# A change to a kernel

A Trainium2 kernel in Tile for eight cores. Each change is traced through the code before it is run; then its result is given, and at the end why.

## The reference

~~~python
import numpy as np
import jax
import jax.numpy as jnp
def _softmax(x, axis=-1):
    return jax.nn.softmax(x, axis=axis)
def _gelu(x):
    return jax.nn.gelu(x, approximate=True)
def _silu(x):
    return jax.nn.silu(x)
def _sigmoid(x):
    return jax.nn.sigmoid(x)
def _layernorm(x, axis=-1, eps=1e-05):
    m = jnp.mean(x, axis=axis, keepdims=True)
    v = jnp.var(x, axis=axis, keepdims=True)
    return (x - m) / jnp.sqrt(v + eps)
def _scatter_add(tgt, idx, src, axis=0):
    return tgt.at[idx].add(src)
def _segment_sum(src, seg, n):
    return jax.ops.segment_sum(src, seg, n)
kernel_name = 'mk_rec_standalone_d1_rec_r8_53cfa7'
def setup_float32(seed: int=0):
    np.random.seed(seed)
    _w = jnp.asarray
    def _rec_inputs():
        import jax
        import jax.numpy as jnp
        _rk = jax.random.key(0)
        r_x = -0.000392918 + 0.999932 * jax.random.normal(jax.random.fold_in(_rk, 1), (2048, 32, 64), jnp.float32)
        return r_x
    r_x = _rec_inputs()
    def _L0_rec_setup():
        import jax, jax.numpy as jnp
        import numpy as np
        BATCH = 1024
        NUM_FIELDS = 32
        EMBED_DIM = 64
        NUM_IX = NUM_FIELDS * (NUM_FIELDS - 1) // 2
        key = jax.random.key(0)
        kx, kk = jax.random.split(key)
        x = jax.random.normal(kx, (BATCH, NUM_FIELDS, EMBED_DIM), dtype=jnp.float32)
        fan = EMBED_DIM + EMBED_DIM
        limit = float(np.sqrt(6.0 / fan))
        kernel = jax.random.uniform(kk, (EMBED_DIM, NUM_IX, EMBED_DIM), dtype=jnp.float32, minval=-limit, maxval=limit)
        return {'x': x, 'kernel': kernel}
    _L0_rec_all = _L0_rec_setup()
    _L0_rec_in = {k: v for k, v in _L0_rec_all.items() if k in ('kernel',)}
    del _L0_rec_all
    return {'r_x': r_x, 'L0_rec_kernel': _L0_rec_in['kernel']}
def reference_float32(r_x, L0_rec_kernel):
    import jax
    import jax.numpy as jnp
    def _L0_rec_ref(x, kernel):
        import jax, jax.numpy as jnp
        import numpy as np
        BATCH = 1024
        NUM_FIELDS = 32
        EMBED_DIM = 64
        NUM_IX = NUM_FIELDS * (NUM_FIELDS - 1) // 2
        num_fields = x.shape[1]
        row, col = np.triu_indices(num_fields, k=1)
        p = x[:, row]
        q = x[:, col]
        out = jnp.einsum('bni,oni,bno->bn', p, kernel, q)
        return out
    y = _L0_rec_ref(r_x, L0_rec_kernel)
    return y
_drawn_inputs = setup_float32
def setup_float32(seed=0):
    import zlib
    import numpy as np
    out = dict(_drawn_inputs(seed))
    spreads = {}
    factors = {}
    for name, (base, spread) in spreads.items():
        noise = np.random.default_rng([zlib.crc32(name.encode()), seed]).standard_normal(out[name].shape)
        drawn = base * np.exp(spread * noise) if base else spread * noise
        out[name] = jnp.asarray(drawn.astype(out[name].dtype))
    for name, factor in factors.items():
        out[name] = (out[name] * factor).astype(out[name].dtype)
    return out
def setup_inputs():
    return {k: jnp.asarray(v).astype(jnp.bfloat16) for k, v in setup_float32(0).items()}
def reference(**inputs):
    out = reference_float32(**{k: v.astype(jnp.float32) for k, v in inputs.items()})
    return jax.tree.map(lambda v: v.astype(jnp.bfloat16), out)
~~~

## The kernel

This version passes the check below.

~~~python
import concourse.bass as bass
import concourse.tile as tile
from concourse import mybir
from concourse.masks import make_identity
from concourse.replica_groups import get_cc_xor_peer_info
F, E, B = 32, 64, 256
NIX = F * (F - 1) // 2
BF = mybir.dt.bfloat16
FP = mybir.dt.float32
MUL = mybir.AluOpType.mult
ET = mybir.EngineType
CHUNKS = [(13, 12, 14, 15, 9, 8, 7, 6), (3, 2, 1, 0), (5, 4), (11, 10)]
XP = ((0, 8), (8, 12), (12, 14), (14, 16))
HEAD = [[(13, 1), (13, 2)], [(12, 2), (12, 3)], [(12, 1), (14, 1)]]
def n0(r):
    return r * (F - 1) - r * (r - 1) // 2
def nof(r, c):
    return n0(r) + c - r - 1
def input_shard_spec():
    return {"r_x": (("core_a", "core_b", "hbm"), None, None)}
class Group:
    def __init__(self, ci):
        self.ci = ci
        self.cells = {}
        self.diag = False
def plan_chunk(ci, ks):
    ds = sorted({k // 2 for k in ks})
    last = ci == len(CHUNKS) - 1
    def group(tiles):
        g = Group(ci)
        for jj, (k, j) in enumerate(tiles):
            for h in range(2):
                g.cells[(h, jj)] = ("p", k, 2 * k + 2 * j + h)
        return g
    head = [[group(t)] for t in HEAD] if ci == 0 else []
    quads, lones, twos, ones = [], [], [], []
    for k in ks[4:] if ci == 0 else ks:
        t = [(k, j) for j in range(1, 16 - k)]
        if ci == 0:
            t.sort(reverse=True)
        while len(t) >= 4:
            quads.append([group(t[0:2]), group(t[2:4])])
            t = t[4:]
        if len(t) >= 2:
            twos.append(t[:2])
            t = t[2:]
        ones += t
        if len(twos) == 2:
            lo, hi = sorted(twos)
            twos = []
            quads.append([group([lo[0], hi[0]]), group([lo[1], hi[1]])])
    lones += [group(t) for t in twos]
    ones.sort(key=lambda t: ks.index(t[0]))
    lones += [group(sorted(ones[i:i + 2])) for i in range(0, len(ones), 2)]
    g = Group(ci)
    g.diag = True
    for i, d in enumerate(ds):
        g.cells[(i // 2, i % 2)] = ("d", d, None)
    lones.insert(0 if last else len(lones), g)
    items = head + quads + [[q] for q in lones]
    groups = [q for it in items for q in it]
    segs, w, col = [], 0, {}
    for d in ds:
        lo, hi = n0(4 * d), n0(4 * d + 4)
        if segs and segs[-1][1] == lo:
            segs[-1] = (segs[-1][0], hi, segs[-1][2])
        else:
            segs.append((lo, hi, w))
        for n in range(lo, hi):
            col[n] = w + n - lo
        w += hi - lo
    return groups, col, w, segs, items
UNITS = """
0 1 3 5 56 62 17 16 18 41+39 21 13 20 46 33 35+31 25+30 34 45 40+38 32 19+22 43 14+15 36 24 44 12+9 37 49 10
57 27+29 47 54+52 58 53+51 42 7+8 6 61 23 63 59+60 64 4 48+50 11 55 26+28 2
"""
ORDER = """
m0 c0 t12 m1 k12 t8 x0 k8 m2 c1 x1 M3 c2 m4 r1 x2 c4 x50 m8 c8 M5 m6 m7 p45 x3 r3 x45 t4 c6 m10 r2 x39 c7 c10
m11 k4 t0 m9 x38 c11 c9 m12 k0 M17 x47 m15 c12 r8 c15 r6 r7 m14 p27 x6 M16 c14 m19 x27 c19 p30 r9 r12 r4 x7
m23 c23 x23 M18 m13 c13 m24 r5 c24 p25 x8 r11 x41 r0 m22 M21 m30 c22 c30 r14 x11 p25 x10 m25 c25 M20 x21 m29
r23 r22 c29 m27 r21 p30 x12 r18 m28 c27 M33 r13 x16 c28 m34 c34 r25 p17 r10 x14 m26 r15 M45 m38 c26 c38 r16
r17 m37 r33 r19 m40 x32 p17 x18 c37 c40 x49 r45 M32 x28 m42 r26 r20 m39 r29 r34 c42 r27 m46 p37 x20 c39 M43 o0
x19 c46 m41 c41 r32 r30 m31 p9 x22 r40 c31 x13 r38 m35 x9 M36 r37 m48 p37 r41 c35 r39 m50 c48 r28 r46 c50 x24
M44 x15 m53 r43 r24 m56 c53 p46 x26 x46 m51 M49 c56 r42 c51 m55 p4 c55 r44 x29 r36 x36 m57 M47 r35 c57 r31 m54
p4 m52 r49 x33 r48 r50 x31 r47 M58 x48 o1 c54 m62 r51 r57 c52 c62 m59 x35 M61 r53 c59 m60 r58 x34 c60 x5 r52
r55 p43 r54 r56 o2 x40 m64 x43 c64 r62 m63 r61 c63 r59 x42 x44 r60 r63 r64 o3
"""
TR = {12: 2, 8: 4, 4: 4, 0: 4}
def schedule():
    units = [[int(g) for g in u.split("+")] for u in UNITS.split()]
    pooled, ops = {}, []
    for w in ORDER.split():
        op, a = w[0], int(w[1:])
        if op in "mM":
            ops.append(("mm1", a, op == "M"))
        elif op == "p":
            ops.append(("pool", a, pooled.get(a, 0)))
            pooled[a] = pooled.get(a, 0) + 1
        elif op == "x":
            ops.append(("mult", a, pooled.get(a, 0)))
        elif op == "o":
            ops += [("mine", a), ("send", a)]
        else:
            name = {"c": "copy", "r": "red", "t": "tr", "k": "xa"}[op]
            ops.append((name, a, TR[a]) if op in "tk" else (name, a))
    return ops, units
def kernel(tc, ins, outs):
    nc = tc.nc
    x, kern = ins["r_x"], ins["L0_rec_kernel"]
    out = outs[0]
    plans = [plan_chunk(ci, c) for ci, c in enumerate(CHUNKS)]
    xf = x[:, :, :].rearrange("(t p) f e -> t p (f e)", p=128)
    kap = kern[:, :, :]
    with tc.sbuf_pool(name="const", bufs=1) as cp, tc.sbuf_pool(name="st1", bufs=8) as st1, tc.sbuf_pool(name="st2", bufs=4) as st2, tc.sbuf_pool(name="pr1", bufs=16) as pr1, tc.sbuf_pool(name="pr2", bufs=8) as pr2, tc.psum_pool(name="sums", bufs=2) as accp, tc.psum_pool(name="mms", bufs=2) as mms, tc.psum_pool(name="mmd", bufs=1) as mmd:
        xa = cp.tile([128, 16, B], BF, name="xa")
        xd = cp.tile([128, 9, B], BF, name="xd")
        zero = cp.tile([128, 512], BF, name="zero")
        both = cp.tile([128, 2], BF, name="both")
        ident = cp.tile([128, 128], BF, name="ident")
        xn = [cp.tile([128, 2, (b - a) * 128], BF, name=f"xn{a}") for a, b in XP]
        make_identity(nc, ident[:])
        nc.vector.memset(zero[:, 0:128], 0.0)
        nc.vector.memset(zero[:, 128:512], 0.0)
        nc.vector.memset(both[:], 0.0)
        nc.vector.memset(both[0:64, 0:1], 1.0)
        nc.vector.memset(both[64:128, 1:2], 1.0)
        kts = {}
        def load_x(i, eng):
            a, b = XP[i]
            eng.dma_start(xn[i][:], xf[:, :, a * 128:b * 128].rearrange("t p f -> p t f"))
        def load_k(klo, khi, eng=nc.sync):
            nlo, nhi = n0(2 * klo), n0(2 * khi + 2)
            kt = cp.tile([128, nhi - nlo, E], BF, name=f"kt{klo}")
            for k in range(klo, khi + 1):
                kts[k] = (kt, nlo)
            src = bass.AP(kap.tensor, kap.offset + nlo * E, [[0, 2], [NIX * E, 64], [1, (nhi - nlo) * E]])
            eng.dma_start(kt[:].rearrange("p n e -> p (n e)"), src)
        def kw(r, c, h):
            kt, nlo = kts[r // 2]
            return kt[h * 64:h * 64 + 64, nof(r, c) - nlo, :]
        load_x(3, nc.sync)
        load_k(13, 15)
        load_x(2, nc.sync)
        load_k(12, 12)
        load_x(1, nc.sync)
        load_k(9, 9)
        load_k(8, 8)
        load_x(0, nc.sync)
        for k in (7, 6, 3):
            load_k(k, k)
        def load_xd(lo):
            a = lo * 8
            nc.sync.dma_start(xd[0:64, a // 2:a // 2 + 4, :], xa[0:64, a:a + 8:2, :])
            nc.sync.dma_start(xd[64:128, a // 2:a // 2 + 4, :], xa[0:64, a + 1:a + 8:2, :])
        mine = [cp.tile([128, 2, p[2]], BF, name=f"mine{ci}") for ci, p in enumerate(plans)]
        every = [cp.tile([128, 8, 2, p[2]], BF, name=f"every{ci}") for ci, p in enumerate(plans)]
        def transposes(k0, nk, pool, nm):
            tp = pool.tile([128, nk, B], BF, name=nm)
            i = [j for j, (a, b) in enumerate(XP) if a <= k0 < b][0]
            for k in range(nk):
                o = (k0 - XP[i][0] + k) * 128
                for t in range(2):
                    nc.tensor.transpose(tp[:, k, t * 128:t * 128 + 128], xn[i][:, t, o:o + 128], ident[:])
            return tp
        groups = [g for p in plans for g in p[0]]
        plan, units = schedule()
        where = {g: (u, i) for u, m in enumerate(units) for i, g in enumerate(m)}
        ng = len(groups)
        sums = {}
        prod, staged, src = {}, {}, {}
        def mm1(gi, direct):
            g = groups[gi]
            pool, nm = (mmd, "tpd") if direct else (mms, "tps")
            tp = pool.tile([128, 2, 2, B], FP, name=nm)
            src[gi] = tp
            for j in range(2):
                for p in range(2):
                    for h in range(2):
                        it = g.cells.get((h, j))
                        if it is None:
                            continue
                        dst = tp[p * 64:p * 64 + 64, h, j, :]
                        if it[0] == "p":
                            _, k, c = it
                            hs = h * 64
                            lhs = kw(2 * k + p, c, h)
                            rhs = xa[hs:hs + 64, c // 2, :]
                        else:
                            kk = 2 * it[1] + p
                            lhs = kw(2 * kk, 2 * kk + 1, 1)
                            rhs = xa[64:128, kk, :]
                        nc.tensor.matmul(dst, lhs, rhs, start=True, stop=True, skip_group_check=True)
        def partner(g):
            if g.diag:
                d = [it[1] for it in g.cells.values()]
                if len(d) == 4:
                    return xd[:, d[0]:d[0] + 6, :].rearrange("p (h j) b -> p h j b", j=3)[:, :, 0:2, :]
                return xd[:, d[0]:d[0] + len(d), :]
            ks = [g.cells[(0, j)][1] for j in range(len(g.cells) // 2)]
            if len(ks) == 1:
                return xa[:, ks[0]:ks[0] + 1, :].to_broadcast([128, 2, B])
            k0, k1 = ks
            ap = xa[:, k0:k0 + 1, :].to_broadcast([128, 2, B]) if k0 == k1 else xa[:, k0:k1 + 1:k1 - k0, :]
            return ap.unsqueeze(1).to_broadcast([128, 2, 2, B])
        def view(g, t, i=0):
            t = t[:, 2 * i:2 * i + 2]
            if g.diag and len(g.cells) < 4:
                return t.rearrange("p h j b -> p (h j) b")[:, 0:len(g.cells), :]
            if len(g.cells) == 2:
                return t[:, :, 0, :]
            return t
        def buf(d, u, pools, nm):
            if u not in d:
                n = len(units[u])
                d[u] = pools[n - 1].tile([128, 2 * n, 2, B], BF, name=f"{nm}{n}")
            return d[u]
        def stage(gi):
            u, i = where[gi]
            nc.scalar.copy(view(groups[gi], buf(staged, u, (st1, st2), "st"), i), view(groups[gi], src[gi]))
        def mult(u, lo, hi=None, eng=nc.vector):
            g = groups[units[u][0]]
            pr = buf(prod, u, (pr1, pr2), "pr")
            st = staged.get(u, src.get(units[u][0]))
            if g.diag or len(g.cells) < 4:
                return eng.tensor_tensor(view(g, pr), view(g, st), partner(g), op=MUL)
            hi = hi or 2 * len(units[u])
            x = partner(g)[:, 0:1]
            if hi - lo > 1:
                x = x.to_broadcast([128, hi - lo, 2, B])
            return eng.tensor_tensor(pr[:, lo:hi], st[:, lo:hi], x, op=MUL)
        def red(gi):
            g = groups[gi]
            ci = g.ci
            _, col, w, _, _ = plans[ci]
            if ci not in sums:
                sums[ci] = accp.tile([128, 2, 256], FP, name="sums")
                nc.tensor.matmul(sums[ci][:, :, 0:w], zero[:, 0:128], zero[:, 0:2 * w].rearrange("p (t n) -> p t n", t=2), start=True, stop=True, skip_group_check=True)
            u, i = where[gi]
            for (h, j), (kind, k, c) in sorted(g.cells.items()):
                r = (2 * k, 2 * k + 1) if kind == "p" else (4 * k, 4 * k + 2)
                a, b = (col[nof(q, c if kind == "p" else q + 1)] for q in r)
                for t in range(2):
                    nc.tensor.matmul(sums[ci][:, t, a:b + 1:b - a], prod[u][:, 2 * i + h, j, t * 128:t * 128 + 128], both[:], start=False, stop=True, skip_group_check=True)
        def send(cc, ci):
            for arm in tc.SwitchCoreId([ET.Pool, ET.SP], n=256):
                rank = arm.logical % 8
                infos = [get_cc_xor_peer_info(arm.logical % 128 ^ rank ^ r, r, node_id_4=arm.node_id_4) for r in range(1, 8)]
                if rank:
                    i = infos[rank - 1]
                    cc.remote_dma(every[ci][:, rank], mine[ci][:], remote_sem=cc.sems[ci], pid=i.peer_pid, routing_id=i.peer_routing_id, dma_engine_mask=i.peer_dma_mask)
                    continue
                for lo, hi, o in plans[ci][3]:
                    nc.sync.dma_start(out[:B, lo:hi].rearrange("(t p) n -> p t n", p=128), mine[ci][:, :, o:o + hi - lo])
                cc.wait_inc(cc.sems[ci], sum(bin(i.peer_dma_mask).count("1") for i in infos), acquire=[every[ci][:]])
                got = every[ci][:, 1:].rearrange("p r t n -> p (r t) n")
                for lo, hi, o in plans[ci][3]:
                    nc.sync.dma_start(out[B:, lo:hi].rearrange("(r p) n -> p r n", p=128), got[:, :, o:o + hi - lo])
        with tc.collective(replica_groups=[list(range(8))], shared_outs=[e[:] for e in every], sems=len(CHUNKS)) as cc:
            cc.wait_entry_barrier(synchronizes=[])
            with tc.manual_schedule(engines={ET.PE, ET.Activation, ET.DVE, ET.SP, ET.Pool}):
                warm = mmd.tile([128, 2, 512], FP, name="tpd")
                def dummies(n):
                    for i in range(n):
                        nc.tensor.matmul(warm[0:64, 0, 0:127], zero[:, 0:64], zero[:, 0:127], start=True, stop=True, skip_group_check=True)
                dummies(17)
                tt = transposes(14, 2, mms, "tps")
                dummies(5)
                nc.vector.tensor_copy(xa[:, 14:16, :], tt[:])
                pend, prev = {}, None
                for op, *a in plan:
                    if op == "mm1":
                        mm1(*a)
                    elif op == "copy":
                        stage(a[0])
                    elif op == "mult":
                        prev = mult(*a)
                    elif op == "pool":
                        ins = mult(a[0], a[1], a[1] + 1, nc.gpsimd)
                        if prev is not None:
                            tc.add_manual_dep(ins.ins, prev.ins.name, mybir.DependencyInfo(mybir.DependencyClass.Sync, mybir.DependencyReason.DATA), reason="shared SBUF port")
                    elif op == "send":
                        send(cc, a[0])
                    elif op == "red":
                        red(a[0])
                    elif op == "tr":
                        pend[("x", a[0])] = transposes(a[0], a[1], mmd, "tpd")
                    elif op == "xa":
                        nc.vector.tensor_copy(xa[:, a[0]:a[0] + a[1], :], pend[("x", a[0])][:])
                        if a[0] == 0:
                            load_xd(1)
                            load_xd(0)
                            for k in (2, 1, 0):
                                load_k(k, k)
                            load_k(4, 5)
                            load_k(10, 11)
                    elif op == "mine":
                        eng = nc.vector.tensor_copy if a[0] == len(CHUNKS) - 1 else nc.scalar.copy
                        eng(mine[a[0]][:], sums[a[0]][:, :, 0:plans[a[0]][2]])
~~~

## The check

Each version is built for the chip and then run in the instruction-level simulator with its race detector on. The run must end, and the outputs must be finite and agree with the reference within bounds. A version can fail by a data race, a semaphore race, a deadlock, NaN or inf, wrong values, a read of memory that it has not written, or a refusal by the build. The simulator fills memory that was never written with NaN and refuses most reads of bytes that still belong to an earlier tile. Tile gives a tile its slot at its first write; tiles of one tag take their slots in the order in which the code first writes them, while other ready work may be reordered; a deadlock over slots is found when the kernel is built.

## Change 1, to the kernel above

~~~diff
--- before.py
+++ after.py
@@ -71,19 +71,19 @@
         w += hi - lo
     return groups, col, w, segs, items
 UNITS = """
-0 1 3 5 56 62 17 16 18 41+39 21 13 20 46 33 35+31 25+30 34 45 40+38 32 19+22 43 14+15 36 24 44 12+9 37 49 10
-57 27+29 47 54+52 58 53+51 42 7+8 6 61 23 63 59+60 64 4 48+50 11 55 26+28 2
+0 1 3 6 56 62 17 16 18 39+41 21 13 20 46 33 35+34 28+26 31 42 37+38 44 22+19 32 14+15 36 24 45 12+9 40 49 10
+57 27+29 47 54+52 58 53+51 43 7+8 5 61 23 63 59+60 64 4 48+50 11 55 25+30 2
 """
 ORDER = """
-m0 c0 t12 m1 k12 t8 x0 k8 m2 c1 x1 M3 c2 m4 r1 x2 c4 x50 m8 c8 M5 m6 m7 p45 x3 r3 x45 t4 c6 m10 r2 x39 c7 c10
-m11 k4 t0 m9 x38 c11 c9 m12 k0 M17 x47 m15 c12 r8 c15 r6 r7 m14 p27 x6 M16 c14 m19 x27 c19 p30 r9 r12 r4 x7
-m23 c23 x23 M18 m13 c13 m24 r5 c24 p25 x8 r11 x41 r0 m22 M21 m30 c22 c30 r14 x11 p25 x10 m25 c25 M20 x21 m29
-r23 r22 c29 m27 r21 p30 x12 r18 m28 c27 M33 r13 x16 c28 m34 c34 r25 p17 r10 x14 m26 r15 M45 m38 c26 c38 r16
-r17 m37 r33 r19 m40 x32 p17 x18 c37 c40 x49 r45 M32 x28 m42 r26 r20 m39 r29 r34 c42 r27 m46 p37 x20 c39 M43 o0
-x19 c46 m41 c41 r32 r30 m31 p9 x22 r40 c31 x13 r38 m35 x9 M36 r37 m48 p37 r41 c35 r39 m50 c48 r28 r46 c50 x24
-M44 x15 m53 r43 r24 m56 c53 p46 x26 x46 m51 M49 c56 r42 c51 m55 p4 c55 r44 x29 r36 x36 m57 M47 r35 c57 r31 m54
-p4 m52 r49 x33 r48 r50 x31 r47 M58 x48 o1 c54 m62 r51 r57 c52 c62 m59 x35 M61 r53 c59 m60 r58 x34 c60 x5 r52
-r55 p43 r54 r56 o2 x40 m64 x43 c64 r62 m63 r61 c63 r59 x42 x44 r60 r63 r64 o3
+m0 t12 k12 c0 m1 t8 c1 m2 x0 k8 x1 M3 c2 m4 r1 c4 m8 p45 x2 M6 c8 m5 x50 m7 c5 x3 r3 x45 x39 c7 t4 k4 m10 m11
+r2 c10 t0 m9 x38 k0 c11 m12 x47 M17 c9 c12 r7 r5 m15 r8 m14 p27 x6 x27 M16 c15 p30 m22 c14 r12 r11 x7 r9 c22
+m23 M18 c23 m13 c13 m24 r6 r0 c24 x23 p25 x8 m19 x41 M21 c19 m26 r4 c26 x11 r14 m28 c28 p25 x10 M20 m29 r23
+x21 p30 r19 c29 m27 c27 r21 x12 r18 m30 x16 M33 c30 r10 m31 r28 c31 r13 p17 m25 x14 c25 M42 x32 m38 r16 c38
+r17 r15 m40 r33 r22 p17 x18 m37 M44 x49 c40 x28 m43 r42 c37 r25 r20 m41 c43 r27 r29 r31 c41 p37 x20 o0 m46 M32
+c46 x19 m39 c39 r44 r26 m34 r37 r38 m35 p9 x22 M36 r40 x13 x9 c34 p37 m48 x24 r41 c35 r39 m50 r30 M45 c48 m53
+x15 r32 c50 r46 r24 m56 c53 m51 p46 x26 M49 x46 r43 c56 c51 r45 m55 p4 r34 x29 c55 x36 m57 M47 r36 p4 x33 r35
+c57 m54 m52 r48 o1 r49 c54 x31 c52 x48 r50 M58 x35 m62 r51 r47 r53 c62 m59 x34 M61 r57 m60 r54 c59 c60 x5 r55
+p43 r56 r58 r52 o2 m64 x40 m63 r62 x43 c64 r61 c63 r59 x42 r60 x44 r63 r64 o3
 """
 TR = {12: 2, 8: 4, 4: 4, 0: 4}
 def schedule():
@@ -115,15 +115,21 @@
         xa = cp.tile([128, 16, B], BF, name="xa")
         xd = cp.tile([128, 9, B], BF, name="xd")
         zero = cp.tile([128, 512], BF, name="zero")
-        both = cp.tile([128, 2], BF, name="both")
+        pairs = cp.tile([128, 2], BF, name="pairs")
+        spread = {}
         ident = cp.tile([128, 128], BF, name="ident")
         xn = [cp.tile([128, 2, (b - a) * 128], BF, name=f"xn{a}") for a, b in XP]
         make_identity(nc, ident[:])
         nc.vector.memset(zero[:, 0:128], 0.0)
         nc.vector.memset(zero[:, 128:512], 0.0)
-        nc.vector.memset(both[:], 0.0)
-        nc.vector.memset(both[0:64, 0:1], 1.0)
-        nc.vector.memset(both[64:128, 1:2], 1.0)
+        nc.vector.memset(pairs[:], 0.0)
+        nc.vector.memset(pairs[0:64, 0:1], 1.0)
+        nc.vector.memset(pairs[64:128, 1:2], 1.0)
+        for k in (13, 12, 14, 15, 9, 8, 7, 6, 3, 2, 1, 0, 5, 4, 11, 10):
+            spread[k] = cp.tile([128, 63 - 2 * k], BF, name=f"spread{k}")
+            nc.gpsimd.memset(spread[k][:], 0.0)
+            nc.gpsimd.memset(spread[k][0:64, 0:1], 1.0)
+            nc.gpsimd.memset(spread[k][64:128, 62 - 2 * k:63 - 2 * k], 1.0)
         kts = {}
         def load_x(i, eng):
             a, b = XP[i]
@@ -237,10 +243,14 @@
                 nc.tensor.matmul(sums[ci][:, :, 0:w], zero[:, 0:128], zero[:, 0:2 * w].rearrange("p (t n) -> p t n", t=2), start=True, stop=True, skip_group_check=True)
             u, i = where[gi]
             for (h, j), (kind, k, c) in sorted(g.cells.items()):
-                r = (2 * k, 2 * k + 1) if kind == "p" else (4 * k, 4 * k + 2)
-                a, b = (col[nof(q, c if kind == "p" else q + 1)] for q in r)
                 for t in range(2):
-                    nc.tensor.matmul(sums[ci][:, t, a:b + 1:b - a], prod[u][:, 2 * i + h, j, t * 128:t * 128 + 128], both[:], start=False, stop=True, skip_group_check=True)
+                    wt = prod[u][:, 2 * i + h, j, t * 128:t * 128 + 128]
+                    if kind == "p":
+                        a = col[nof(2 * k, c)]
+                        nc.tensor.matmul(sums[ci][:, t, a:a + 63 - 2 * k], wt, spread[k][:], start=False, stop=True, skip_group_check=True)
+                    else:
+                        a, b = col[n0(4 * k)], col[n0(4 * k + 2)]
+                        nc.tensor.matmul(sums[ci][:, t, a:b + 1:b - a], wt, pairs[:], start=False, stop=True, skip_group_check=True)
         def send(cc, ci):
             for arm in tc.SwitchCoreId([ET.Pool, ET.SP], n=256):
                 rank = arm.logical % 8
~~~

### Trace

1. The hunks in order.
 - `UNITS` and `ORDER`: regroups which groups share a staged or product tile, and reorders PE, ScalarE, VectorE and Pool work. Touches tags `tps`, `tpd`, `st1/st2`, `pr1/pr2`, `sums`.
 - Constants: `both` becomes `pairs`, and sixteen `spread{k}` tiles of shape [128, 63-2k] are set by `nc.gpsimd.memset`.
 - `red`: pair cells now write a contiguous range `a:a + 63 - 2 * k` of `sums` with `spread[k]`. Diagonal cells keep the stepped pair of columns with `pairs`.

2. Are the units legal? Group numbers follow from `plan_chunk`. Chunk 0 holds 0..18: head 0-2; k=9 gives 3,4; k=8 gives 5,6; mixed (8,9) gives 7,8; k=7 gives 9-12; k=6 gives 13-16; lone 17; diagonal 18. Chunk 1 holds 19..46: k=3 19-24, k=2 25-30, k=1 31-36, k=0 37-42, mixed 43,44, lone 45, diagonal 46. Chunk 2 holds 47..58 and chunk 3 holds 59..64. A two-group unit uses the partner of its first group, so both members need the same k pattern. `39+41` is k=0, `35+34` k=1, `28+26` k=2, `22+19` k=3, `14+15` k=6, `12+9` k=7, `25+30` and `27+29` k=2, `7+8` share (8,9). The others are 37+38, 54+52, 53+51, 59+60 and 48+50, each in one k. Every group appears once, so this closes.

3. Does `ORDER` deadlock over PSUM slots? `tps` has two slots, `tpd` one. First trips: `tt` takes one `tps` slot and is copied out before the plan. `m0`, `c0`, `m1`, `c1`, `m2` then never exceed two. `t12` is drained by `k12` before `t8`, `t8` by `k8` before `M3`, `M3` by `x2` before `M6`, `M6` by `x3` before `t4`, `t4` by `k4` before `t0`, and `t0` by `k0` before `M17`. Middle: `m37 M44 x49 c40 x28 m43 r42 c37 r25 r20 m41` has 37 and 43 live, and `c37` precedes `m41`. `M44` follows `x18`, which drains direct group 42. Late: `m54 m52` follows `c57`, and `c54`, `c52` precede `m62`; `M58` follows `x33`, `M61` follows `x35`. This closes.

4. Data order: k=7 first appears at `m10 m11`, after `k4`. Loads for k=2,1,0, 4-5 and 10-11 are issued at `k0`, before `m30`, `m28`, `m26` and the rest, so no `kts` lookup is early. `M18`, the first diagonal, follows `k0` and thus `load_xd`.

5. Reductions and `sums` slots: chunk 0's last reductions `r17 r15` come before `o0`. Chunk 1's 28 reductions end with `r35` before `o1`. `r48` opens chunk 2's tile while chunk 1 is live, which uses the slot that `o0` released. `r62` opens chunk 3 after `o1`. Two buffers suffice. `p30`, `p25`, `p17`, `p37` and `p4` each occur twice and fill both rows of a single-group unit without an `x`. `p9`, `p27`, `p45`, `p46` and `p43` fill row 0 and the later `x` fills the remainder, because `mult` gets `lo` from the count. Staging and product tiles are released by later `x`, `p` and `r` entries with few live at once: before `r6 r0`, the long-held `pr1` units include 0, 45 and 3, under the 16 buffers. This closes.

6. SBUF space: the sixteen spreads have 768 columns in all, 1536 bytes per partition plus padding. Existing tiles come to about 103,648 bytes of constants and 98,304 of rings, roughly 201,950 in total against about 212,800 usable. Even with padding the growth fits by several KiB.

7. Are the spread tiles fully written? `memset(spread[k][:], 0.0)` covers all 128 partitions, then two one-column memsets put 1.0 at column 0 for partitions 0-63 and at column 62-2k for partitions 64-127. They are tracked tile writes preceding PE's reads. Pool writes SBUF only, and the matmul operands are bf16 in SBUF. `pairs` is written as `both` was. No unwritten read arises.

8. Does the contiguous output stay in bounds? Largest end in chunk 1: k=3, row 6, n0(6)=171, c=31 gives a=171+24=195, end 195+57=252, within 256. k=2 ends at 144+59=203 and k=0 at 30+63=93. Chunk 0's k=14, c=31 gives a=124+(492-468)=148, ending at 183. All stay in half t of one bank, so no bank or tile is crossed.

9. Does the second 1.0 land on the right column? The removed code used `col[nof(2k, c)]` and `col[nof(2k+1, c)]`. With n0(r)=31r-r(r-1)/2, n0(2k+1)-n0(2k)=31-2k. `nof` subtracts one more from the column term for the second row, so b-a=30-2k. By numbers, k=13, c=28: n0(26)=481, a-index 482; n0(27)=486, b-index 486; the distance is 4. The new tile has its second one at 62-26=36. At k=0, c=2: nof(0,2)=1, nof(1,2)=31, distance 30, against 62 in the tile. The two rows lie in one four-row segment, so `col` preserves these distances. The spread is 32 columns too far for every k.

10. Could another term restore it? The matmul computes wt.T @ spread: column 0 sums partitions 0-63 (row 2k), and column 62-2k sums partitions 64-127 (row 2k+1). Nothing else adds the latter to column b. For k=0, c=2 the row-1 sum is added to column 63 instead of 31, corrupting another output while column 31 loses its pair sum. The opening `start=True` matmul zeroes 0:w and sets those columns' written bits; the Trainium skill's PSUM page states that a matmul without `first_mm` adds where the bit is set and overwrites where it is clear. So misplaced values inside w are added; those beyond w are overwritten, outside the range that `mine` reads.

11. Is there NaN before that? The zero columns of `spread` add 0 times finite products, and `mine` copies only 0:w, which the opening matmul wrote. Values remain finite.

12. Weighing: schedule, slots, space and bounds close on the printed lines. The column distance is certain on every schedule: odd-row pair sums are missing from their places and pollute others. The forecast is a completed run with finite, wrong output.

Verdict before the run: it gives wrong values (chance of passing: 2 in 100).

### Result

The version gave wrong values.

~~~text
AssertionError: relative error 9.004379e-01 > 2e-2
assert 0.9004379406241816 < 0.02
~~~

## Trying a fix

Step 9 found it: `spread[k]` holds its second 1.0 at column 62 - 2k, while the two outputs lie 30 - 2k apart. The relative error 9.004379e-01 against the bound 2e-2 fits misplaced odd-row sums. Tile width, memset and output range each need 32 columns less.

~~~diff
--- before.py
+++ after.py
@@ -127,8 +127,8 @@
         nc.vector.memset(pairs[64:128, 1:2], 1.0)
         for k in (13, 12, 14, 15, 9, 8, 7, 6, 3, 2, 1, 0, 5, 4, 11, 10):
-            spread[k] = cp.tile([128, 63 - 2 * k], BF, name=f"spread{k}")
+            spread[k] = cp.tile([128, 31 - 2 * k], BF, name=f"spread{k}")
             nc.gpsimd.memset(spread[k][:], 0.0)
             nc.gpsimd.memset(spread[k][0:64, 0:1], 1.0)
-            nc.gpsimd.memset(spread[k][64:128, 62 - 2 * k:63 - 2 * k], 1.0)
+            nc.gpsimd.memset(spread[k][64:128, 30 - 2 * k:31 - 2 * k], 1.0)
         kts = {}
         def load_x(i, eng):
@@ -248,5 +248,5 @@
                     if kind == "p":
                         a = col[nof(2 * k, c)]
-                        nc.tensor.matmul(sums[ci][:, t, a:a + 63 - 2 * k], wt, spread[k][:], start=False, stop=True, skip_group_check=True)
+                        nc.tensor.matmul(sums[ci][:, t, a:a + 31 - 2 * k], wt, spread[k][:], start=False, stop=True, skip_group_check=True)
                     else:
                         a, b = col[n0(4 * k)], col[n0(4 * k + 2)]
~~~

Column 0 now serves row 2k and column 30 - 2k serves row 2k + 1, so each sum lands on its own output and the columns between gain zero. Every range ends inside 0:w, and the spreads shrink to 256 columns in all. For k=15 the width is 1, which no pair cell uses. A schedule fault hidden by the wrong values remains possible but unlikely, since the run reached the comparison with finite outputs. Chance of passing: 93 in 100.

The patched version passed the check.

The run confirms values within bounds, with the schedule, slots and space accepted; it says nothing of a chip, where the patched version was not run. The patch cures the fault and gives up nothing of the change. "Tile width, memset and output range each need 32 columns less" is too strong: only the 1.0 must move. The wider windows end by column 252 of 256, and the columns past the second 1.0 would bring only zeros. No hunk was tested alone.

## Why change 1 failed

The rule is index arithmetic in the code: the second 1.0 of a contiguous selector must stand as far from the first as the second output column stands from the first. `nof(2k, c)` and `nof(2k + 1, c)` set that distance, and `col` keeps it because both rows lie in one segment. The removed slice `a:b + 1:b - a` took its step from the same two indices, so it could not miss. A chip would compute the same misplaced sums and return wrong outputs.

The trace in hindsight. The forecast was right, by the real cause. Step 9 decided it, and step 10 closed the way out by showing that nothing else adds the odd-row sum to its own column. Steps 9 and 10 hold in what carries the verdict. One detail of step 10 needs care: past `w` only the first window to reach a column overwrites it, because that write sets the bit and later windows add; `mine` reads none of those columns. The recounts in steps 2, 6 and 8 hold: 65 groups once each, 768 spread columns, ends 252, 203, 93 and 183.

Step 5 rested partly on assertion: "few live at once" names three held units and does not count a peak. That the failing version reached a comparison settles its deadlock doubt, and step 6's doubt over space. Step 7 did not ask how the Pool memsets of one tile are ordered on silicon, where the memset that starts at partition 64 is counted over the Q7 cores from that partition. The patched version has the same overlapping memsets, and its pass does not settle it.

To carry over. When a stepped two-column matmul output is replaced by a contiguous window, recompute the distance between the two destination columns from the index functions, and compare it with the distance between the two 1.0s in the new selector, with concrete rows as a check.
